# A change to a kernel

A Trainium2 kernel in raw Bass. Each change is traced through the code before it is run; then its result is given, and at the end why.

## The inputs

From the reference program:

~~~python
kernel_name = 'mk_gnn_resnorm_d1_gnn_r8_07de26'
~~~

The reference program's inputs, by name, type and shape:

~~~text
x: float32 [12500, 64]
src: int32 [400000]
dst: int32 [400000]
L0_gnn_w_lin: float32 [64, 64]
L0_gnn_b_lin: float32 [64]
L0_gnn_enc_in_w: float32 [64, 192]
L0_gnn_enc_in_b: float32 [192]
L0_gnn_enc_out_w: float32 [64, 64]
L0_gnn_enc_out_b: float32 [64]
L0_gnn_enc_ff_w: float32 [64, 64]
L0_gnn_enc_ff_b: float32 [64]
L0_gnn_pma_lin_w: float32 [64, 64]
L0_gnn_pma_lin_b: float32 [64]
L0_gnn_pma_seed: float32 [1, 64]
L0_gnn_pma_in_w: float32 [64, 192]
L0_gnn_pma_in_b: float32 [192]
L0_gnn_pma_out_w: float32 [64, 64]
L0_gnn_pma_out_b: float32 [64]
L0_gnn_pma_ff_w: float32 [64, 64]
L0_gnn_pma_ff_b: float32 [64]
L0_gnn_dec_in_w: float32 [64, 192]
L0_gnn_dec_in_b: float32 [192]
L0_gnn_dec_out_w: float32 [64, 64]
L0_gnn_dec_out_b: float32 [64]
L0_gnn_dec_ff_w: float32 [64, 64]
L0_gnn_dec_ff_b: float32 [64]
~~~

## The kernel

This version passes the check below. Parts that the changes do not touch are left out, as marked.

~~~python
from contextlib import ExitStack
import concourse.bass as bass
from concourse import mybir
ALU = mybir.AluOpType
ACT = mybir.ActivationFunctionType
F32 = mybir.dt.float32
I32 = mybir.dt.int32
BF16 = mybir.dt.bfloat16
AX_X = mybir.AxisListType.X
P = 128
D = 64
DEG = 32
QUADS = P // DEG
OCT = 8
PAIRS = OCT // 2
OCTS_PER_IT = P // (QUADS * OCT)
RING = 8
# ... lines 18 to 20 left out
SAMPLES = 1250
SAMPLE_TILES = 10
ROW = 3 * D
# ... lines 24 to 29 stand in the diff
L_NORM = 3
L_ATTEND = 4
# ... lines 32 to 44 left out
AT_SEARCH = -6
AT_STRETCH = -8
AT_SHIFT = -4
AT_ROWS = -15
class Step:
    def __init__(self, group, at, octets):
        self.group, self.at, self.looped, self.octets = group, at, not isinstance(group, int), octets
# ... lines 52 to 54 left out
    def batch(self, lag):
        return self.group * (PERIOD // 2) + (self.at - lag) // 2
    def iteration(self, lag):
# ... lines 58 to 63 stand in the diff
        return self.looped or 0 <= self.at - lag < self.octets
    def has_batch(self, lag):
        return (self.at - lag) % 2 == 0 and (self.looped or 0 <= self.at - lag < self.octets)
    def has_iteration(self, lag):
        return (self.at - lag) % 4 == 0 and (self.looped or 0 <= self.at - lag < self.octets)
def wait(eng, sem, count):
    if isinstance(count, int) and count <= 0:
        return
    eng.wait_ge(sem, count)
def wait_apart(eng, sem, count, passed):
    if isinstance(count, int) and count <= 0:
        return
    eng.wait_ge(sem, count)
    if not isinstance(count, int):
        eng.sem_inc(passed, 1)
def gnn_kernel(nc, a, out):
    x, src, dst = a["x"], a["src"], a["dst"]
    w = {k[len("L0_gnn_"):]: v for k, v in a.items() if k.startswith("L0_gnn_")}
    N, E = x.shape[0], src.shape[0]
    ITS = -(-N // P)
    NPAD = ITS * P
# ... lines 85 to 90 stand in the diff
    assert x.shape[1] == D and SAMPLES * STRIDE == E and STRIDE % DEG == 0 and WIN < 512 and ITS % 2 == 0
    SAMPLE_ROWS = SAMPLES // SAMPLE_TILES
    assert (SAMPLES - 1) // 16 * 16 == SAMPLES - 2 and ITS - (CHUNKS - 1) * CHUNK == 2 and CHUNKS > STAGED
# ... lines 94 to 99 stand in the diff
        return min(max(-(-N // QUADS) - octet * OCT, 0), OCT)
    LOOP_FROM = L_Y + 1
    GROUPS = (OCTETS - LOOP_FROM) // PERIOD - 1
    LOOP_TO = LOOP_FROM + PERIOD * GROUPS
    END = OCTETS + L_Y
    EARLY = (LOOP_TO - 1 - L_Y) // OCTS_PER_IT + 1
    NORM_PARTS = 7
    PARTS = [(EARLY * i // NORM_PARTS, EARLY * (i + 1) // NORM_PARTS) for i in range(NORM_PARTS)] + [(EARLY, ITS)]
    assert LOOP_TO + 1 + 2 * NORM_PARTS < END
    with ExitStack() as ctx:
        def sb(name, shape, dt=F32):
            return ctx.enter_context(nc.sbuf_tensor(name, shape, dt))
        def sem(name):
            return ctx.enter_context(nc.semaphore(name))
        win_table = nc.dram_tensor("win_table", (SAMPLES, 2 * WIN), I32).ap()
        table = nc.dram_tensor("node_table", (N, ROW), F32).ap()
        gathered = sb("gathered", [P, RING, OCT * ROW])
        probs_diag = sb("probs_diag", [P, 2, 2 * OCT, P])
        qT = sb("qT", [P, 4, 512])
        hT = sb("hT", [P, RING, 512])
        h_apart = sb("h_apart", [P, 2, PAIRS, QUADS, 2, DEG])
        h2 = sb("h2", [P, 2, 512])
        xb = sb("xb", [P, 2, 512])
# ... lines 123 to 129 stand in the diff
        share = sb("share", [P, 16])
        idx = sb("idx", [P, 4, DEG], I32)
        count_turned = sb("count_turned", [P, DEG])
        count_slot = sb("count_slot", [P, ITS * DEG])
        rows = sb("rows", [P, ITS, D])
# ... lines 135 to 141 left out
        pool_part = sb("pool_part", [P, 512])
# ... lines 143 to 152 left out
        ident = sb("ident", [P, P])
# ... lines 154 to 157 left out
        iota_j = sb("iota_j", [P, DEG])
# ... lines 159 to 162 left out
        wtab = sb("wtab", [P, ROW])
# ... lines 164 to 181 left out
        samples = sb("samples", [P, SAMPLES])
        sample_i = sb("sample_i", [SAMPLE_ROWS, SAMPLE_TILES], I32)
# ... lines 184 to 205 stand in the diff
        ps_slots = ps_scores.rearrange("p o (t j) -> p o t j", j=DEG)
        ps_iota = ps[:, B_S, 256:256 + DEG]
# ... lines 208 to 211 left out
        ps_samples = psf[:, 5 * 512:5 * 512 + SAMPLES]
# ... lines 213 to 215 left out
        w_tab = sem("w_tab")
        w_tab_pe = sem("w_tab_pe")
        samples_in = sem("samples_in")
        samples_ps = sem("samples_ps")
        samples_sb = sem("samples_sb")
        table_in = sem("table_in")
        out_done = sem("out_done")
        pool_cst = sem("pool_cst")
        pool_zero = sem("pool_zero")
        dve_zero = sem("dve_zero")
        parts_zero = sem("parts_zero")
        dve_chain = sem("dve_chain")
        prep = sem("prep")
# ... lines 229 to 233 left out
        x_turned = sem("x_turned")
        x_copied = sem("x_copied")
# ... lines 236 to 245 stand in the diff
        shifted = sem("shifted")
        count_ok = sem("count_ok")
        counts_read = sem("counts_read")
        g_in = [sem(f"g_in{i}") for i in range(RING)]
        idx_ready = sem("idx_ready")
# ... lines 251 to 299 left out
        ln_inv = sem("ln_inv")
        ln_shifted = sem("ln_shifted")
# ... lines 302 to 307 stand in the diff
            with eng.Fori(0, GROUPS) as group:
                for k in range(PERIOD):
                    body(Step(group, LOOP_FROM + k, OCTETS))
# ... lines 311 to 313 left out
        def vec(name, lo=0, hi=D):
# ... lines 315 to 347 left out
        POOL_CONSTS = 4
        X_PARTS = [(0, 12), (12, 32), (32, 52), (52, 76), (76, FULL)]
        def part_of(m):
            return sum(1 for lo, _ in X_PARTS if lo <= m) - 1 if m < FULL else len(X_PARTS)
        def by_partition(t):
            return t[0:FULL * P].rearrange("(p m) d -> p m d", m=FULL)
        @block.sync
        def _(sp):
            sp.dma_start(sample_i[:, :], dst.rearrange("(p k n) -> p k n", k=SAMPLE_TILES, n=STRIDE)[:, :, 0],
                         allow_slow_non_contiguous=True).then_inc(samples_in, 16)
            sp.wait_ge(dve_zero, 1)
            sp.dma_start(rows[0:LAST, FULL, :], x[N - LAST:N, :]).then_inc(x_in[len(X_PARTS)], 16)
            for i, (lo, hi) in enumerate(X_PARTS):
# ... lines 361 to 380 stand in the diff
                             bass.AP(tensor=edges.tensor, offset=0, ap=[[STRIDE, whole], [1, WIN]])
                             ).then_inc(table_in, 16)
                sp.dma_start(win_table[whole:SAMPLES, c * WIN:(c + 1) * WIN],
# ... lines 384 to 386 left out
            for part, (lo, end) in enumerate(PARTS):
                sp.wait_ge(normed, part + 1)
                hi = min(end, ITS - 1)
                sp.dma_start(by_partition(out)[:, lo:hi, :], rows[:, lo:hi, :]).then_inc(out_done, 16)
                stores += 1
                if end == ITS:
                    sp.dma_start(out[N - LAST:N, :], rows[0:LAST, ITS - 1, :]).then_inc(out_done, 16)
# ... lines 394 to 396 left out
        def _(pool):
            nc.gpsimd.iota(node_i[:, 0:FULL], [[1, FULL]], 0, QUADS * FULL).then_inc(pool_cst, 1)
            nc.gpsimd.iota(node_i[:, FULL:ITS], [[1, 1]], FULL * P, QUADS).then_inc(pool_cst, 1)
            nc.gpsimd.iota(iota_ji[:, :], [[1, DEG]], 0, 0).then_inc(pool_cst, 1)
            nc.gpsimd.memset(ident[:, :], 0.0).then_inc(pool_zero, 1)
            pool.wait_ge(pool_zero, 1)
            def one_where_zero(view, pattern, base, mult=1):
                nc.gpsimd.affine_select(out=view, in_=view, compare_op=ALU.not_equal, fill=1.0, base=base,
                                        pattern=pattern, channel_multiplier=mult).then_inc(pool_cst, 1)
            one_where_zero(ident[:, :], [[-1, P]], 0)
            def gather_windows(u, buffer, at):
                wait_apart(pool, win_idx_ready, u - (DIRECT - 1), pool_passed)
                pool.indirect_dma_start(
                    out=windows[:, buffer, 0:2 * WIN], out_offset=None, in_=win_table,
                    in_offset=bass.IndirectOffsetOnAxis(ap=win_idx[:, at:at + 1], axis=0)).then_inc(win_in[buffer], 16)
            def gather_direct(u):
# ... lines 413 to 433 stand in the diff
                        pool.wait_ge(table_in, 64)
                    at = s.slot(AT_STRETCH, PERIOD) // OCTS_PER_IT
                    gather_windows(s.iteration(AT_STRETCH), at % 2, at)
# ... lines 437 to 442 stand in the diff
                        out=gathered[:, s.slot(0, RING), t * ROW:(t + 1) * ROW], out_offset=None, in_=table,
                        in_offset=bass.IndirectOffsetOnAxis(
                            ap=idx[:, first // DEG, first % DEG + t:first % DEG + t + 1], axis=0),
                    ).then_inc(g_in[s.slot(0, RING)], 16)
# ... lines 447 to 500 stand in the diff
            pe.transpose(ps[0:D, 3, 3 * D:4 * D], d_in[:, 2 * D:3 * D], ident[0:D, 0:D]).then_inc(prep_pe, 1)
            pe.matmul(ps[0:D, 4, 0:1], p_in[:, 0:D], c_("seed"), start=True, stop=True).then_inc(prep_pe, 1)
            pe.matmul(ps[0:D, 4, 1:2], wraw[:, 0:D], c_("b_lin"), start=True, stop=True).then_inc(prep_pe, 1)
            pe.matmul(ps[0:D, 4, 2:3], wraw[:, 2 * D:3 * D], c_("b_lin"), start=True, stop=True).then_inc(prep_pe, 1)
            pe.wait_ge(prep, 1)
            pe.matmul(ps[:, 6, D:D + 1], both(wkT2_), c_("bq1"), start=True, stop=True).then_inc(prep_pe, 1)
            pe.matmul(ps[:, 6, 3 * D:3 * D + 1], both(wo2), c_("bv1"), start=True, stop=True).then_inc(prep_pe, 1)
            pe.matmul(ps[:, 6, 3 * D + 1:3 * D + 2], both(wkT2), c_("qs"), start=True, stop=True).then_inc(prep_pe, 1)
            pe.matmul(ps[:, 6, 3 * D + 2:3 * D + 3], both(wide), c_("bk2"), start=True, stop=True).then_inc(prep_pe, 1)
# ... lines 510 to 512 left out
                      ).then_inc(prep_pe, 1)
            pe.matmul(ps[0:D, 7, 0:D], wv23[:, 0, :], mats["p_out"][:, :], start=True, stop=True).then_inc(prep_pe, 1)
# ... lines 515 to 520 stand in the diff
                    mm = pe.transpose(ps[:, bank, p * P:(p + 1) * P],
                                      gathered[:, s.slot(0, RING), lo:lo + 2 * ROW - 2:3], ident[:, :])
                return mm
            def step(s):
                if s.has(L_ATTEND):
# ... lines 526 to 528 left out
                    for p in range(PAIRS):
                        for h in range(2):
                            lo = (2 * p + h) * ROW + 2
                            mm = pe.matmul(ps[D * h:D * h + D, B_AV, p * P:(p + 1) * P],
# ... lines 533 to 546 left out
                if s.has(L_BACK):
# ... lines 548 to 552 left out
                    for p in range(PAIRS):
                        mm = pe.transpose(ps[:, B_HX, p * P:(p + 1) * P],
                                          xp[:, s.slot(L_BACK, 2), p * P:(p + 1) * P], ident[:, :])
                    mm.then_inc(back_ps, 1)
                    c = s.slot(L_BACK, OCTS_PER_IT)
                    if c == 0:
                        wait(pe, s2_sb, s.iteration(L_BACK))
                    for p in range(PAIRS):
                        mm = pe.matmul(ps_seed[DEG * c:DEG * c + DEG, :], seed_u[:, 6 - 2 * p:38 - 2 * p],
                                       xp[:, s.slot(L_BACK, 2), p * P:(p + 1) * P],
                                       start=(p == 0), stop=(p == PAIRS - 1))
                    mm.then_inc(seed_ps, 1)
# ... lines 565 to 572 stand in the diff
                    wait(pe, h2_sb, s.octet(L_FF - 1))
                    pe.matmul(ps[:, B_FF, :], ff_diag[:, :], h2[:, s.slot(L_FF, 2), :], start=True, stop=True
# ... lines 575 to 581 left out
                if s.has_iteration(L_POOL):
                    wait(pe, weights2_ok, s.iteration(L_POOL) + 1)
                    wait(pe, y_ok, s.iteration(L_POOL))
                    wait(pe, back_sb, s.octet(L_POOL - OCTS_PER_IT))
                    for c in range(OCTS_PER_IT):
                        mm = pe.matmul(ps[DEG * c:DEG * c + DEG, B_POOL, :],
# ... lines 588 to 594 left out
                if s.has_iteration(L_OUT):
                    if s.has_iteration(L_WEIGHTS):
                        wait(pe, weights2_ok, s.iteration(L_WEIGHTS) + 1)
# ... lines 598 to 602 left out
                if s.has_batch(L_SCORES):
                    wait(pe, p_norm, s.batch(L_SCORES))
                    wait(pe, q_sb, s.octet(L_SCORES - 2))
                    wait_apart(pe, h_parted, s.octet(L_SCORES - 2) * 2, pe_passed)
# ... lines 607 to 613 stand in the diff
                        for p in range(PAIRS):
                            for q in range(QUADS):
                                lo = p * P + DEG * q
                                mm = pe.matmul(
# ... lines 618 to 621 left out
                    mm.then_inc(s_ps, 1)
            def fin_op(s, lag, ready, out_, lhs, rhs):
                wait_apart(pe, ready, s.iteration(lag) + 1, pe_passed)
                if rhs is ident:
                    mm = pe.transpose(out_, lhs[:, :], rhs[0:lhs.shape[0], 0:lhs.shape[0]])
                else:
                    mm = pe.matmul(out_, lhs[:, :], rhs[:, :], start=True, stop=True)
                mm.then_inc(fin_ps, 1)
            steps(pe, step)
        @block.scalar
        def _(act):
            def copy(o, i):
# ... lines 634 to 654 stand in the diff
                    nc.scalar.activation(hid1[:, :], ps_fin[0:D, :], ACT.Identity, bias=c_("b1")).then_inc(hid1_ok, 1)
                if s.has_iteration(L_OUT):
                    wait(act, fin_ps, s.iteration(L_OUT) * 6 + 4)
                    nc.scalar.activation(hid2[:, :], ps_fin[0:D, :], ACT.Identity, bias=c_("b3")).then_inc(hid2_ok, 1)
                if s.has_iteration(L_SEED_T):
                    wait(act, s2_diff, s.iteration(L_SEED_T) + 1)
                    nc.scalar.activation(scores2[:, :], scores2[:, :], ACT.Exp).then_inc(p2_exp, 1)
                if s.has_iteration(L_DEC1):
                    wait(act, fin_ps, s.iteration(L_DEC1) * 6 + 1)
                    copy(pooledT[:, :], ps_fin[0:D, :]).then_inc(pooledT_ok, 1)
# ... lines 665 to 668 left out
                if s.has(0):
# ... lines 670 to 679 left out
                    wait(act, h2_sb, s.octet(RING - 1))
                    copy(hT[:, s.slot(0, RING), :], ps[:, B_HX, :]).then_inc(h_sb, 1)
# ... lines 682 to 686 left out
                if s.has_batch(L_SOFTMAX):
                    wait(act, s_diff, s.batch(L_SOFTMAX) + 1)
# ... lines 689 to 695 stand in the diff
                                     ).then_inc(ln_std, 1)
            steps(act, step)
            deviation(EARLY, ITS, 2)
        @block.vector
        def _(dve):
            V = nc.vector
            chained = [0]
            def link(ins):
                chained[0] += 1
                ins.then_inc(dve_chain, 1)
                dve.wait_ge(dve_chain, chained[0])
# ... lines 707 to 720 stand in the diff
                                       float(-(QUADS * DEG - 1) * FULL * q), None, ALU.add)
            link(last)
            for q in range(QUADS):
                last = V.tensor_scalar(node_f[DEG * q:DEG * q + DEG, FULL:ITS], node_i[DEG * q:DEG * q + DEG, FULL:ITS],
# ... lines 725 to 733 left out
            def weights_done(ins, n):
                ins.then_inc(w_tab, 1)
                dve.wait_ge(w_tab, n)
            dve.wait_ge(w_first, 16 * len(FIRST_LOADS))
            V.tensor_copy(wtab[:, 1:ROW:3], wlin[:, :])
            dve.wait_ge(w_tab_pe, 2)
            V.tensor_copy(wlinT, ps[0:D, 3, 0:D])
            V.tensor_copy(wkT2_[:, 1, :], ps[0:D, 3, D:2 * D])
            weights_done(V.tensor_copy(wkT2_[:, 0, :], ps[0:D, 3, D:2 * D]), 1)
            dve.wait_ge(w_tab_pe, 4)
            for i in range(2):
# ... lines 745 to 765 stand in the diff
                dve.wait_ge(sampled, count)
            def rows_of(u, at):
                count_rows(u, at, u + 1)
                V.tensor_scalar(win_idx[:, at:at + 1], win_row[:, at:at + 1], -1.0, None, ALU.add).then_inc(win_idx_ready, 1)
            def elements_of(u):
                count_rows(u, u % 2, u + 1)
                V.tensor_scalar(win_first[:, u:u + 1], win_row[:, u % 2:u % 2 + 1], -1.0, float(STRIDE), ALU.add, ALU.mult
                                ).then_inc(win_first_ok, 1)
# ... lines 774 to 787 stand in the diff
                V.tensor_scalar(flags[1][:, :], dst_win, node, None, ALU.is_lt, ALU.add, accum_out=below[:, :]
                                ).then_inc(found, 1)
                V.tensor_scalar(flags[2][:, :], dst_win, node, None, ALU.is_le, ALU.add, accum_out=upto[:, :]
                                ).then_inc(found, 1)
                dve.wait_ge(found, u * 2 + 2)
                V.tensor_copy(below_i[:, :], below[:, :]).then_inc(found_int, 1)
                V.tensor_scalar(count[:, h, :], upto[:, :], below[:, :], float(DEG), ALU.subtract, ALU.min
                                ).then_inc(found_int, 1)
                dve.wait_ge(found_int, u * 2 + 2)
                V.tensor_tensor(below_bits[:, :], below_i[:, :].broadcast_to((P, BITS)), bit_of[:, :], ALU.bitwise_and
                                ).then_inc(bits_ok, 1)
                V.tensor_scalar(count_quad[:, h, :], quad_of[:, :], count[:, h, :], None, ALU.mult).then_inc(count_ok, 1)
                V.transpose(count_turned[:, :], count[:, h, :].broadcast_to((P, DEG))).then_inc(bits_ok, 1)
                wait_apart(dve, bits_ok, u * 2 + 2, dve_passed)
                V.tensor_copy(count_slot[:, bass.ds(u * DEG, DEG)], count_turned[:, :])
            def shift(u, buffer, bits):
                src_win = windows[:, buffer, WIN:2 * WIN + DEG]
                for b in bits:
                    far = min((1 << b) - 1, WIN - (1 << b)) + DEG
                    V.copy_predicated(src_win[:, 0:far], below_bits[:, b:b + 1].broadcast_to((P, far)),
                                      src_win[:, 1 << b:(1 << b) + far]).then_inc(shifted, 1)
                    wait_apart(dve, shifted, u * BITS + (BITS - b), dve_passed)
            def index_of(buffer, at):
# ... lines 811 to 844 stand in the diff
                V.tensor_copy(t, mats["enc_out"][:, :])
            for i in range(2):
# ... lines 847 to 862 left out
            link(V.tensor_tensor(c_("b1"), c_("b1"), c_("seed"), ALU.add))
            for t, n in ((ff_diag, P), (mats["p_ff"], D), (mats["d_ff"], D)):
# ... lines 865 to 873 stand in the diff
                if s.has_batch(L_SOFTMAX):
                    n = s.batch(L_SOFTMAX)
                    dve.wait_ge(s_ps, n + 1)
                    V.tensor_tensor(
                        empty[:, :].rearrange("p (o t j) -> p o t j", o=2, j=DEG),
                        ps_iota.unsqueeze(1).unsqueeze(1).broadcast_to((P, 2, OCT, DEG)),
                        count_slot[:, bass.ds(n * 16, 16)].rearrange("p (o t) -> p o t", o=2).unsqueeze(3).broadcast_to(
                            (P, 2, OCT, DEG)), ALU.is_ge).then_inc(mask_ok, 1)
# ... lines 882 to 938 left out
                part = -1 if s.looped else s.at - (LOOP_TO + 1)
                if part == 0:
                    moments(0, EARLY, 0)
                part = part // 2 - 1 if part % 2 == 0 and part // 2 <= NORM_PARTS else -1
# ... lines 943 to 990 left out
                if s.has_iteration(L_POOL):
                    m = s.iteration(L_POOL)
                    dve.wait_ge(pool_ps, m + 1)
                    V.tensor_tensor(pool_part[:, :].rearrange("p (t d) -> p t d", d=D),
                                    ps[:, B_POOL, :].rearrange("p (t d) -> p t d", d=D),
                                    tile_of[:, :].unsqueeze(2).broadcast_to((P, OCT, D)), ALU.mult
                                    ).then_inc(pool_own, 1)
                    dve.wait_ge(pool_own, m + 1)
# ... lines 999 to 1017 stand in the diff
                for q in range(first, last):
                    lo = DEG * q
                    V.transpose(probs_diag[lo:lo + DEG, s.slot(L_NORM, 4) // 2, :, lo:lo + DEG],
                                pr[lo:lo + DEG, :].rearrange("p (t j) -> p t j", j=DEG)).then_inc(p_diag, 1)
            def out_rows(s):
                m = s.iteration(L_OUT)
                if s.has_iteration(L_WEIGHTS):
                    dve.wait_ge(seedT_ps, s.iteration(L_WEIGHTS) + 1)
# ... lines 1026 to 1044 left out
            def moments(lo, hi, before):
                dve.wait_ge(stats_ok, hi)
                mean, half, var = (lnv[:, i, lo:hi] for i in range(3))
# ... lines 1048 to 1057 left out
            def by_row(part, i):
                lo, hi = PARTS[part]
                return lnv[:, i, lo:hi].unsqueeze(2).broadcast_to((P, hi - lo, D))
            def norm_shift(part):
                lo, hi = PARTS[part]
                if lo in (0, EARLY):
                    first, last = (0, EARLY) if lo == 0 else (EARLY, ITS)
# ... lines 1065 to 1068 left out
            def norm_scale(part):
                lo, hi = PARTS[part]
# ... lines 1071 to 1092 left out
~~~

## The check

Each version is built for the chip and then run in the instruction-level simulator with its race detector on. The run must end, and the outputs must be finite and agree with the reference within bounds. A version can fail by a data race, a semaphore race, a deadlock, NaN or inf, wrong values, a read of memory that it has not written, or a refusal by the build. The simulator fills memory that was never written with NaN and refuses most reads of bytes that still belong to an earlier tile.

## Change 1, to the kernel above

~~~diff
--- before.py
+++ after.py
@@ -24,6 +24,8 @@
 CHUNK = 4
 STAGED = 16
 DIRECT = 4
+FILLED = 3
+DIRECT_BUFFER = (0, 1, 2, 2)
 PERIOD = 16
 L_SCORES = 1
 L_SOFTMAX = 2
@@ -58,6 +60,8 @@
         return self.group * (PERIOD // 4) + (self.at - lag) // 4
     def round(self, lag):
         return self.group * (PERIOD // RING) + (self.at - lag) // RING
+    def period(self, lag):
+        return self.group + (self.at - lag) // PERIOD
     def slot(self, lag, n):
         return (self.at - lag) % n
     def has(self, lag):
@@ -85,6 +89,7 @@
     LAST = N - (ITS - 1) * P
     FULL = ITS - 1
     CHUNKS = -(-ITS // CHUNK)
+    FILLS = 2 * FILLED
     OCTETS = -(-N // (QUADS * OCT))
     STRIDE = E // SAMPLES
     WIN = STRIDE + DEG
@@ -94,6 +99,20 @@
     assert STAGED * CHUNK * ROW == RING * OCT * ROW
     BITS = 9
     SHIFTS = 6
+    FILL_AFTER = (13, 16, 19, 22)
+    ITEMS = [item for c in range(CHUNKS)
+             for item in [("chunk", c)] + [("fill", f) for f, at in enumerate(FILL_AFTER) if at == c]]
+    AHEAD = len(ITEMS)
+    ITEMS += [("fill", f) for f in range(len(FILL_AFTER), FILLS)]
+    def pairs_in(i):
+        kind, n = ITEMS[i]
+        return (min((n + 1) * CHUNK, ITS) - n * CHUNK) // 2 if kind == "chunk" else CHUNK // 2
+    def place_of(i):
+        kind, n = ITEMS[i]
+        return n if kind == "fill" or n < STAGED else STAGED // 2 + (n - STAGED) % (STAGED // 2)
+    def kept_from(i):
+        kind, n = ITEMS[i]
+        return n if kind == "fill" else n - STAGED // 2 if n >= STAGED else None
     def tiles_of(octet):
         if not isinstance(octet, int):
             return OCT
@@ -123,7 +142,7 @@
         xp = sb("xp", [P, 2, 512])
         xp_rows = sb("xp_rows", [P, RING, 512])
         empty = sb("empty", [P, 512])
-        consts = sb("consts", [P, 512])
+        consts = sb("consts", [P, 2 * P])
         probs = sb("probs", [P, 2, 512])
         top = sb("top", [P, 16])
         total = sb("total", [P, 16])
@@ -184,22 +203,23 @@
         sample_f = sb("sample_f", [SAMPLE_ROWS, SAMPLE_TILES])
         sample_diag = xp_rows[0:SAMPLE_ROWS, :, :].rearrange("p s n -> p (s n)")[
             :, 24 * D:24 * D + SAMPLES].rearrange("p (k r) -> p k r", k=SAMPLE_TILES)
-        ones = sb("ones", [SAMPLE_ROWS, P])
-        flags = [sb(f"flags{i}", [P, n]) for i, n in enumerate((SAMPLES, WIN, WIN))]
+        ones = pool_part[0:SAMPLE_ROWS, 0:P]
+        flags = [sb(f"flags{i}", [P, n], BF16) for i, n in enumerate((SAMPLES, WIN, WIN))]
         win_row = sb("win_row", [P, 4])
         win_idx = sb("win_idx", [P, 4], I32)
         win_first = sb("win_first", [P, DIRECT])
         win_elem = sb("win_elem", [P, DIRECT], I32)
-        windows = sb("windows", [P, 2, 2 * WIN + DEG], I32)
+        windows = sb("windows", [P, 3, 2 * WIN + DEG], I32)
         below = sb("below", [P, 1])
         below_i = sb("below_i", [P, 1], I32)
         upto = sb("upto", [P, 1])
         below_bits = sb("below_bits", [P, BITS], I32)
         bit_of = sb("bit_of", [P, BITS], I32)
-        count = sb("count", [P, 2, 1])
-        count_quad = sb("count_quad", [P, 2, QUADS])
+        count = sb("count", [P, 4, 1])
+        count_quad = sb("count_quad", [P, 4, QUADS])
         staged = gathered[:, :, :].rearrange("p s n -> p (s n)").rearrange("p (c n) -> p c n", c=STAGED)
         turned = qT[:, 0:2, 0:2 * P]
+        x_slots = hT[:, RING // 2:RING, :].rearrange("p s n -> p (s n)")
         ps = ctx.enter_context(nc.psum_tensor("ps", [P, 8, 512], F32))
         B_Q, B_HX, B_S, B_AV, B_FF, B_POOL, B_SEED = 0, 1, 2, 4, 5, 6, 7
         ps_scores = ps[:, B_S:B_S + 2, :].rearrange("p o n -> p (o n)").rearrange("p (o n) -> p o n", o=2)[:, :, 0:256]
@@ -236,10 +256,11 @@
         tab_ps = sem("tab_ps")
         tab_even = sem("tab_even")
         tab_odd = sem("tab_odd")
-        tab_out = [sem(f"tab_out{i}") for i in range(-(-CHUNKS // 8))]
+        tab_out = [sem(f"tab_out{i}") for i in range(-(-CHUNKS // 4))]
+        x_got = [sem(f"x_got{i}") for i in range(FILLS)]
         samples_read = sem("samples_read")
         x_in = [sem(f"x_in{i}") for i in range(6)]
-        win_in = [sem(f"win_in{i}") for i in range(2)]
+        win_in = [sem(f"win_in{i}") for i in range(3)]
         found = sem("found")
         found_int = sem("found_int")
         bits_ok = sem("bits_ok")
@@ -302,6 +323,9 @@
         normed = sem("normed")
         pe_passed, pool_passed, dve_passed = sem("pe_passed"), sem("pool_passed"), sem("dve_passed")
         block = ctx.enter_context(nc.Block())
+        def gathers_of(s, lag, tiles):
+            first = 1 if s.slot(lag, RING) < FILLED else 0
+            return s.round(lag) * (16 * OCT) + (16 * tiles - 16 * OCT * first)
         def steps(eng, body):
             for t in range(LOOP_FROM):
                 body(Step(0, t, OCTETS))
@@ -361,20 +385,20 @@
                 sp.dma_start(rows[:, lo:hi, :], by_partition(x)[:, lo:hi, :]).then_inc(x_in[i], 16)
             sp.wait_ge(dve_zero, 2)
             later = WEIGHT_LOADS + DIAG_LOADS
-            for c in range(CHUNKS):
-                for d_, s_ in later[c::CHUNKS]:
+            for i, (kind, c) in enumerate(ITEMS):
+                if kind == "fill":
+                    continue
+                for d_, s_ in later[c:12 * len(later):12] if c < 12 else []:
                     sp.dma_start(d_, s_).then_inc(w_in, 16)
-                sp.wait_ge(tab_even, c + 1)
-                sp.wait_ge(tab_odd, c + 1)
+                sp.wait_ge(tab_even, i + 1)
+                sp.wait_ge(tab_odd, i + 1)
+                chunk = staged[:, place_of(i), :]
                 if c < CHUNKS - 1:
                     sp.dma_start(by_partition(table)[:, c * CHUNK:(c + 1) * CHUNK, :],
-                                 staged[:, c % STAGED, :].rearrange("p (m n) -> p m n", m=CHUNK)
-                                 ).then_inc(tab_out[c // 8], 16)
+                                 chunk.rearrange("p (m n) -> p m n", m=CHUNK)).then_inc(tab_out[c // 4], 16)
                 else:
-                    sp.dma_start(by_partition(table)[:, FULL - 1, :], staged[:, c % STAGED, 0:ROW]
-                                 ).then_inc(tab_out[c // 8], 16)
-                    sp.dma_start(table[N - LAST:N, :], staged[0:LAST, c % STAGED, ROW:2 * ROW]
-                                 ).then_inc(tab_out[c // 8], 16)
+                    sp.dma_start(by_partition(table)[:, FULL - 1, :], chunk[:, 0:ROW]).then_inc(tab_out[c // 4], 16)
+                    sp.dma_start(table[N - LAST:N, :], chunk[0:LAST, ROW:2 * ROW]).then_inc(tab_out[c // 4], 16)
             whole = (SAMPLES - 1) // 16 * 16
             for c, edges in enumerate((dst, src)):
                 sp.dma_start(win_table[0:whole, c * WIN:(c + 1) * WIN],
@@ -413,21 +437,27 @@
                 pool.wait_ge(win_elem_ready, u + 1)
                 for c, edges in enumerate((dst, src)):
                     pool.indirect_dma_start(
-                        out=windows[:, u % 2, c * WIN:(c + 1) * WIN], out_offset=None,
+                        out=windows[:, DIRECT_BUFFER[u], c * WIN:(c + 1) * WIN], out_offset=None,
                         in_=edges.rearrange("(n o) -> n o", o=1),
-                        in_offset=bass.IndirectOffsetOnAxis(ap=win_elem[:, u:u + 1], axis=0)).then_inc(win_in[u % 2], 16)
-            for u in range(2):
+                        in_offset=bass.IndirectOffsetOnAxis(ap=win_elem[:, u:u + 1], axis=0)).then_inc(win_in[DIRECT_BUFFER[u]], 16)
+            nc.gpsimd.memset(probs_diag[:, :, :, :], 0.0).then_inc(parts_zero, 1)
+            nc.gpsimd.memset(h_apart[:, :, :, :, :, :], 0.0).then_inc(parts_zero, 1)
+            for u in range(3):
                 gather_direct(u)
+            pool.wait_ge(idx_ready, 1)
+            for t in range(FILLED * OCT):
+                pool.indirect_dma_start(
+                    out=x_slots[:, t * D:(t + 1) * D], out_offset=None, in_=x,
+                    in_offset=bass.IndirectOffsetOnAxis(ap=idx[:, 0, t:t + 1], axis=0)).then_inc(x_got[t // CHUNK], 16)
             for i in range(len(tab_out)):
-                stored = 2 if i == len(tab_out) - 1 else 8
+                stored = 2 if i == len(tab_out) - 1 else 4
                 pool.wait_ge(tab_out[i], 16 * stored)
             def step(s):
                 if not s.has(0):
                     return
-                if not s.looped and s.at in (0, 12 + AT_STRETCH):
-                    u = 2 + (s.at > 0)
-                    pool.wait_ge(idx_ready, u - 1)
-                    gather_direct(u)
+                if not s.looped and s.at == 12 + AT_STRETCH:
+                    pool.wait_ge(idx_ready, 3)
+                    gather_direct(3)
                 if s.has_iteration(AT_STRETCH) and (s.looped or s.at >= 16 + AT_STRETCH):
                     wait_apart(pool, idx_ready, s.iteration(AT_STRETCH) - 1, pool_passed)
                     if not s.looped and s.at == 16 + AT_STRETCH:
@@ -437,6 +467,8 @@
                 wait_apart(pool, av_ps, s.octet(RING - 1), pool_passed)
                 if s.has_iteration(0):
                     wait_apart(pool, idx_ready, s.iteration(0) + 1, pool_passed)
+                if not s.looped and s.at < FILLED:
+                    return
                 first = s.slot(0, PERIOD) * OCT
                 for t in range(tiles_of(s.octet(0))):
                     pool.indirect_dma_start(
@@ -447,54 +479,64 @@
             steps(pool, step)
         @block.tensor
         def _(pe):
+            flat = sample_diag[:, :, :].rearrange("p k r -> p (k r)")
+            def spread(lo, hi):
+                pe.matmul(ps_samples[:, lo:hi], ones, flat[:, lo:hi], start=True, stop=True).then_inc(samples_ps, 1)
+            def both(t):
+                return t.rearrange("p a b -> p (a b)")
+            pe.wait_ge(samples_sb, 1)
+            spread(0, 512)
             pe.wait_ge(w_first, 16 * len(FIRST_LOADS))
             pe.wait_ge(pool_cst, POOL_CONSTS)
             pe.transpose(ps[0:D, 3, 0:D], wlin[0:D, :], ident[0:D, 0:D]).then_inc(w_tab_pe, 1)
             pe.transpose(ps[0:D, 3, D:2 * D], wraw[:, D:2 * D], ident[0:D, 0:D]).then_inc(w_tab_pe, 1)
+            spread(512, 1024)
             pe.wait_ge(w_tab, 1)
             pe.matmul(ps[0:D, 4, 0:D], wraw[:, 0:D], wlinT, start=True, stop=True).then_inc(w_tab_pe, 1)
             pe.matmul(ps[0:D, 4, D:2 * D], wraw[:, 2 * D:3 * D], wlinT, start=True, stop=True).then_inc(w_tab_pe, 1)
+            spread(1024, SAMPLES)
             pe.wait_ge(w_tab, 2)
-            def both(t):
-                return t.rearrange("p a b -> p (a b)")
             pe.matmul(ps[:, 3, 2 * D:3 * D], both(wqT2), wkT2_[:, 0, :], start=True, stop=True).then_inc(w_tab_pe, 1)
             pe.matmul(ps[:, 3, 3 * D:4 * D], both(wvT2), mats["enc_out"][:, :], start=True, stop=True
                       ).then_inc(w_tab_pe, 1)
-            pe.wait_ge(samples_sb, 1)
-            flat = sample_diag[:, :, :].rearrange("p k r -> p (k r)")
-            for lo in range(0, SAMPLES, 512):
-                hi = min(lo + 512, SAMPLES)
-                pe.matmul(ps_samples[:, lo:hi], ones[:, :], flat[:, lo:hi], start=True, stop=True
-                          ).then_inc(samples_ps, 1)
-            def turn_x(c):
-                last = min((c + 1) * CHUNK, ITS)
-                for i in sorted({part_of(m) for m in range(c * CHUNK, last)}):
-                    pe.wait_ge(x_in[i], 16)
-                wait(pe, x_copied, c - 1)
-                for k in range((last - c * CHUNK) // 2):
-                    m = c * CHUNK + 2 * k
-                    mm = pe.transpose(ps[:, c % 2, k * P:(k + 1) * P],
-                                      rows[:, m:m + 2, :].rearrange("p m d -> p (m d)"), ident[:, :])
+            def turn_x(i):
+                kind, n = ITEMS[i]
+                wait(pe, x_copied, i - 1)
+                if kind == "fill":
+                    pe.wait_ge(x_got[n], 16 * CHUNK)
+                    for k in range(CHUNK // 2):
+                        lo = (CHUNK * n + 2 * k) * D
+                        mm = pe.transpose(ps[:, i % 2, k * P:(k + 1) * P], x_slots[:, lo:lo + 2 * D], ident[:, :])
+                else:
+                    last = min((n + 1) * CHUNK, ITS)
+                    for part in sorted({part_of(m) for m in range(n * CHUNK, last)}):
+                        pe.wait_ge(x_in[part], 16)
+                    for k in range((last - n * CHUNK) // 2):
+                        m = n * CHUNK + 2 * k
+                        mm = pe.transpose(ps[:, i % 2, k * P:(k + 1) * P],
+                                          rows[:, m:m + 2, :].rearrange("p m d -> p (m d)"), ident[:, :])
                 mm.then_inc(x_turned, 1)
-            turn_x(0)
-            for c in range(CHUNKS):
-                if c + 1 < CHUNKS:
-                    turn_x(c + 1)
-                if c == 0:
-                    pe.wait_ge(w_tab, 3)
-                pe.wait_ge(x_copied, c + 1)
-                wait(pe, tab_even, c - 1)
-                wait(pe, tab_odd, c - 1)
-                if c == 1:
-                    pe.wait_ge(samples_read, 1)
-                for k in range((min((c + 1) * CHUNK, ITS) - c * CHUNK) // 2):
-                    for h in range(2):
-                        mm = pe.matmul(ps[:, 4 + c % 2 - 2 * h, k * ROW:(k + 1) * ROW],
-                                       turned[D * h:D * h + D, c % 2, k * P:(k + 1) * P],
-                                       wtab[D * h:D * h + D, :], start=True, stop=True)
-                mm.then_inc(tab_ps, 1)
-            pe.wait_ge(tab_even, CHUNKS)
-            pe.wait_ge(tab_odd, CHUNKS)
+            def rows_made(lo, hi):
+                turn_x(lo)
+                for i in range(lo, hi):
+                    if i + 1 < hi:
+                        turn_x(i + 1)
+                    if i == 0:
+                        pe.wait_ge(w_tab, 3)
+                    pe.wait_ge(x_copied, i + 1)
+                    wait(pe, tab_even, i - 1)
+                    wait(pe, tab_odd, i - 1)
+                    if i == 1:
+                        pe.wait_ge(samples_read, 1)
+                    for k in range(pairs_in(i)):
+                        for h in range(2):
+                            mm = pe.matmul(ps[:, 4 + i % 2 - 2 * h, k * ROW:(k + 1) * ROW],
+                                           turned[D * h:D * h + D, i % 2, k * P:(k + 1) * P],
+                                           wtab[D * h:D * h + D, :], start=True, stop=True)
+                    mm.then_inc(tab_ps, 1)
+            rows_made(0, AHEAD)
+            pe.wait_ge(tab_even, AHEAD)
+            pe.wait_ge(tab_odd, AHEAD)
             pe.wait_ge(w_in, ALL_WEIGHTS)
             pe.transpose(ps[0:D, 3, D:2 * D], p_in[:, D:2 * D], ident[0:D, 0:D]).then_inc(prep_pe, 1)
             pe.transpose(ps[0:D, 3, 2 * D:3 * D], p_in[:, 2 * D:3 * D], ident[0:D, 0:D]).then_inc(prep_pe, 1)
@@ -515,6 +557,9 @@
             pe.matmul(ps[0:D, 7, D:2 * D], wv23[:, 1, :], mats["d_out"][:, :], start=True, stop=True
                       ).then_inc(prep_pe, 1)
             pe.wait_ge(prep, 2)
+            rows_made(AHEAD, len(ITEMS))
+            pe.wait_ge(tab_even, len(ITEMS))
+            pe.wait_ge(prep, 3)
             def turn(s, c, bank):
                 for p in range(PAIRS):
                     lo = 2 * p * ROW + c
@@ -565,8 +610,12 @@
                 if s.has(0):
                     wait(pe, q_sb, s.octet(0))
                     landed = tiles_of(s.octet(0))
-                    if landed:
-                        pe.wait_ge(g_in[s.slot(0, RING)], s.round(0) * (16 * OCT) + 16 * landed)
+                    if not s.looped and s.at < FILLED:
+                        filled = ITEMS.index(("fill", 2 * s.at + 1)) + 1
+                        pe.wait_ge(tab_even, filled)
+                        pe.wait_ge(tab_odd, filled)
+                    elif landed:
+                        pe.wait_ge(g_in[s.slot(0, RING)], gathers_of(s, 0, landed))
                     turn(s, 0, B_Q).then_inc(q_ps, 1)
                 if s.has(L_FF):
                     wait(pe, xp_sb, s.octet(L_FF))
@@ -607,7 +656,7 @@
                     if s.has_iteration(L_SCORES):
                         m = s.iteration(L_SCORES)
                         wait_apart(pe, count_ok, m + 1, pe_passed)
-                        par = s.slot(L_SCORES, RING) // OCTS_PER_IT
+                        par = s.slot(L_SCORES, PERIOD) // OCTS_PER_IT
                         pe.matmul(ps_counts[:, 0:QUADS], fold, count_quad[:, par, :], start=True, stop=True)
                         pe.matmul(ps_counts[:, QUADS:QUADS + 1], pool_perm, count[:, par, :], start=True, stop=True)
                     for o in range(2):
@@ -634,21 +683,24 @@
                 return nc.scalar.activation(o, i, ACT.Copy)
             for d_, s_ in FIRST_LOADS:
                 act.dma_start(d_, s_).then_inc(w_first, 16)
-            def turned_x(c):
-                width = P * (min((c + 1) * CHUNK, ITS) - c * CHUNK) // 2
-                act.wait_ge(x_turned, c + 1)
-                wait(act, tab_ps, c - 1)
-                copy(turned[:, c % 2, 0:width], ps[:, c % 2, 0:width]).then_inc(x_copied, 1)
-            turned_x(0)
-            for c in range(CHUNKS):
-                if c + 1 < CHUNKS:
-                    turned_x(c + 1)
-                pairs = (min((c + 1) * CHUNK, ITS) - c * CHUNK) // 2
-                act.wait_ge(tab_ps, c + 1)
-                if c >= STAGED:
-                    act.wait_ge(tab_out[(c - STAGED) // 8], 16 * 8)
-                copy(staged[:, c % STAGED, :].rearrange("p (k h n) -> p k h n", k=2, h=2)[:, 0:pairs, 0, :],
-                     ps[:, 4 + c % 2, 0:pairs * ROW].rearrange("p (k n) -> p k n", k=pairs)).then_inc(tab_even, 1)
+            def turned_x(i):
+                width = P * pairs_in(i)
+                act.wait_ge(x_turned, i + 1)
+                wait(act, tab_ps, i - 1)
+                copy(turned[:, i % 2, 0:width], ps[:, i % 2, 0:width]).then_inc(x_copied, 1)
+            def rows_even(lo, hi):
+                turned_x(lo)
+                for i in range(lo, hi):
+                    if i + 1 < hi:
+                        turned_x(i + 1)
+                    act.wait_ge(tab_ps, i + 1)
+                    if kept_from(i) is not None:
+                        act.wait_ge(tab_out[kept_from(i) // 4], 16 * 4)
+                    copy(staged[:, place_of(i), :].rearrange("p (k h n) -> p k h n", k=2, h=2)[:, 0:pairs_in(i), 0, :],
+                         ps[:, 4 + i % 2, 0:pairs_in(i) * ROW].rearrange("p (k n) -> p k n", k=pairs_in(i))
+                         ).then_inc(tab_even, 1)
+            rows_even(0, AHEAD)
+            rows_even(AHEAD, len(ITEMS))
             def step(s):
                 if s.has_iteration(L_DEC2):
                     wait(act, fin_ps, s.iteration(L_DEC2) * 6 + 2)
@@ -689,7 +741,7 @@
                     nc.scalar.activation(ps_scores, ps_scores, ACT.Exp).then_inc(p_exp, 1)
                 if not s.looped and s.at == LOOP_TO + 2:
                     deviation(0, EARLY, 1)
-            act.wait_ge(parts_zero, 1)
+            act.wait_ge(parts_zero, 2)
             def deviation(lo, hi, n):
                 act.wait_ge(ln_ok, 5 * n)
                 nc.scalar.activation(lnv[:, 3, lo:hi], lnv[:, 2, lo:hi], ACT.Sqrt, bias=eps[:, 0:1], scale=1.0
@@ -707,14 +759,21 @@
             V.memset(rows[:, FULL, :], 0.0).then_inc(dve_zero, 1)
             V.memset(ff_diag[:, :], 0.0)
             V.memset(pma_diag[:, :], 0.0).then_inc(dve_zero, 1)
-            V.memset(ones[:, :], 1.0)
+            V.memset(ones, 1.0)
+            dve.wait_ge(pool_cst, POOL_CONSTS)
+            dve.wait_ge(samples_in, 16)
+            link(V.tensor_copy(sample_f[:, :], sample_i[:, :]))
+            V.tensor_tensor(sample_diag[:, :, :],
+                            ident[0:SAMPLE_ROWS, 0:SAMPLE_ROWS].unsqueeze(1).broadcast_to(
+                                (SAMPLE_ROWS, SAMPLE_TILES, SAMPLE_ROWS)),
+                            sample_f[:, :].unsqueeze(2).broadcast_to((SAMPLE_ROWS, SAMPLE_TILES, SAMPLE_ROWS)),
+                            ALU.mult).then_inc(samples_sb, 1)
             V.memset(consts[:, :], 0.0)
             V.memset(windows[:, :, 2 * WIN:2 * WIN + DEG], 0)
             for b in range(BITS):
                 V.memset(bit_of[:, b:b + 1], 1 << b)
             V.memset(seed_u[:, :], 0.0)
             V.memset(eps[:, :], EPS)
-            dve.wait_ge(pool_cst, POOL_CONSTS)
             V.tensor_copy(iota_j[:, :], iota_ji[:, :])
             for q in range(QUADS):
                 last = V.tensor_scalar(node_f[DEG * q:DEG * q + DEG, :], node_i[DEG * q:DEG * q + DEG, :],
@@ -745,21 +804,14 @@
                 V.tensor_copy(wqT2[:, i, :], ps[0:D, 4, 0:D])
                 last = V.tensor_copy(wvT2[:, i, :], ps[0:D, 4, D:2 * D])
             weights_done(last, 2)
-            dve.wait_ge(w_tab_pe, 6)
-            V.tensor_scalar(wtab[:, 0:ROW:3], ps[:, 3, 2 * D:3 * D], D ** -0.5, None, ALU.mult)
-            weights_done(V.tensor_copy(wtab[:, 2:ROW:3], ps[:, 3, 3 * D:4 * D]), 3)
-            dve.wait_ge(samples_in, 16)
-            link(V.tensor_copy(sample_f[:, :], sample_i[:, :]))
-            V.tensor_tensor(sample_diag[:, :, :],
-                            ident[0:SAMPLE_ROWS, 0:SAMPLE_ROWS].unsqueeze(1).broadcast_to(
-                                (SAMPLE_ROWS, SAMPLE_TILES, SAMPLE_ROWS)),
-                            sample_f[:, :].unsqueeze(2).broadcast_to((SAMPLE_ROWS, SAMPLE_TILES, SAMPLE_ROWS)),
-                            ALU.mult).then_inc(samples_sb, 1)
             dve.wait_ge(samples_ps, 3)
             last = V.tensor_copy(samples[:, :], ps_samples)
             last.then_inc(samples_read, 1)
             dve.wait_ge(samples_read, 1)
             link(V.memset(samples[:, 0:1], -1.0))
+            dve.wait_ge(w_tab_pe, 6)
+            V.tensor_scalar(wtab[:, 0:ROW:3], ps[:, 3, 2 * D:3 * D], D ** -0.5, None, ALU.mult)
+            weights_done(V.tensor_copy(wtab[:, 2:ROW:3], ps[:, 3, 3 * D:4 * D]), 3)
             def count_rows(u, h, count):
                 V.tensor_scalar(flags[0][:, :], samples[:, :], node_f[:, bass.ds(u, 1)], None, ALU.is_lt, ALU.add,
                                 accum_out=win_row[:, h:h + 1]).then_inc(sampled, 1)
@@ -774,14 +826,17 @@
                 dve.wait_ge(win_first_ok, u + 1)
                 V.tensor_scalar(win_elem[:, u:u + 1], win_first[:, u:u + 1], float(E - WIN), None, ALU.min
                                 ).then_inc(win_elem_ready, 1)
-            def landed(u, half):
-                direct = 2 if not isinstance(half, int) else min(half + 1, 2)
-                dve.wait_ge(win_in[u], half * 16 + (16 + 16 * direct))
-            def search(u, h, buffer, at):
-                count_edges(u, h, buffer)
-                shift(u, buffer, range(BITS - 1, SHIFTS - 1, -1))
-                shift(u, buffer, range(SHIFTS - 1, -1, -1))
-                index_of(buffer, at)
+            def direct_landed(u):
+                b = DIRECT_BUFFER[u]
+                dve.wait_ge(win_in[b], 32 * DIRECT_BUFFER[0:u + 1].count(b))
+            def landed(s):
+                u = s.iteration(AT_SEARCH)
+                if not s.looped and u < DIRECT:
+                    direct_landed(u)
+                    return DIRECT_BUFFER[u]
+                b = s.slot(AT_SEARCH, RING) // OCTS_PER_IT
+                dve.wait_ge(win_in[b], s.round(AT_SEARCH) * 16 + (32 * DIRECT_BUFFER.count(b) - 16))
+                return b
             def count_edges(u, h, buffer):
                 dst_win = windows[:, buffer, 0:WIN]
                 node = node_f[:, bass.ds(u, 1)]
@@ -811,34 +866,33 @@
                 src_win = windows[:, buffer, WIN:2 * WIN + DEG]
                 V.transpose(idx[:, at, :], src_win[:, 0:DEG]).then_inc(idx_ready, 1)
             elements_of(0)
-            def table_odd(c):
-                pairs = (min((c + 1) * CHUNK, ITS) - c * CHUNK) // 2
-                dve.wait_ge(tab_ps, c + 1)
-                if c >= STAGED:
-                    dve.wait_ge(tab_out[(c - STAGED) // 8], 16 * 8)
-                V.tensor_copy(staged[:, c % STAGED, :].rearrange("p (k h n) -> p k h n", k=2, h=2)[:, 0:pairs, 1, :],
-                              ps[:, 2 + c % 2, 0:pairs * ROW].rearrange("p (k n) -> p k n", k=pairs)
+            def table_odd(i):
+                dve.wait_ge(tab_ps, i + 1)
+                if kept_from(i) is not None:
+                    dve.wait_ge(tab_out[kept_from(i) // 4], 16 * 4)
+                V.tensor_copy(staged[:, place_of(i), :].rearrange("p (k h n) -> p k h n", k=2, h=2)[:, 0:pairs_in(i), 1, :],
+                              ps[:, 2 + i % 2, 0:pairs_in(i) * ROW].rearrange("p (k n) -> p k n", k=pairs_in(i))
                               ).then_inc(tab_odd, 1)
-            for c in range(CHUNKS):
-                table_odd(c)
-                if c in (2, 4, 6):
-                    elements_of(c // 2)
-                if c == 8:
-                    landed(0, 0)
-                    search(0, 0, 0, 0)
-                if c == 12:
-                    landed(1, 0)
-                    search(1, 1, 1, 1)
-                if c == 16:
-                    V.memset(probs_diag[:, :, :, :], 0.0)
-                if c == 18:
-                    V.memset(h_apart[:, :, :, :, :, :], 0.0).then_inc(parts_zero, 1)
+            for i in range(AHEAD):
+                table_odd(i)
+                if i in (1, 3, 10):
+                    elements_of((1, 3, 10).index(i) + 1)
+                if i in (6, 12, 18):
+                    u = i // 6 - 1
+                    direct_landed(u)
+                    count_edges(u, u, u)
+                if i in (7, 13, 19):
+                    u = i // 6 - 1
+                    shift(u, u, range(BITS - 1, SHIFTS - 1, -1))
+                if i in (8, 14, 20):
+                    u = i // 6 - 1
+                    shift(u, u, range(SHIFTS - 1, -1, -1))
+                    index_of(u, u)
             marked = [0]
             def mark(ins):
                 marked[0] += 1
                 ins.then_inc(prep, 1)
                 dve.wait_ge(prep, marked[0])
-            V.tensor_copy(ps_iota, iota_j[:, :])
             dve.wait_ge(w_in, ALL_WEIGHTS)
             dve.wait_ge(prep_pe, 6)
             for t in (wo2[:, 0, :], wo2[:, 1, :]):
@@ -865,9 +919,15 @@
                 V.tensor_tensor(t[:, :], t[:, :], ident[0:n, 0:n], ALU.add)
             V.tensor_copy(mats["wvo2"][:, :], ps[0:D, 7, 0:D])
             mark(V.tensor_tensor(mats["wvo3"][:, :], ps[0:D, 7, D:2 * D], ident[0:D, 0:D], ALU.add))
+            for i in range(AHEAD, len(ITEMS)):
+                table_odd(i)
+            dve.wait_ge(tab_odd, len(ITEMS))
+            mark(V.tensor_copy(ps_iota, iota_j[:, :]))
+            dve.wait_ge(parts_zero, 2)
             def by_slot(ap):
                 return ap.rearrange("p (t j) -> p t j", j=DEG)
             iota_slots = iota_j[:, :].unsqueeze(1).broadcast_to((P, 2, DEG))
+            searched = [0]
             def step(s):
                 if s.has_iteration(L_Y):
                     y_rows(s)
@@ -999,19 +1059,18 @@
                     wait(dve, fin_ps, m * 6 - 5 if s.looped or m > 0 else 0)
                     V.tensor_reduce(pooled[:, :], pool_part[:, :].rearrange("p (t d) -> p d t", d=D), AX_X, ALU.add
                                     ).then_inc(pooled_ok, 1)
-                if s.has_iteration(AT_SEARCH) and (s.looped or s.at >= 8 + AT_SEARCH):
+                if s.has_iteration(AT_SEARCH) and (s.looped or s.at >= 12 + AT_SEARCH):
                     u = s.iteration(AT_SEARCH)
-                    par = s.slot(AT_SEARCH, RING) // OCTS_PER_IT
-                    landed(par, s.round(AT_SEARCH))
-                    count_edges(u, par, par)
-                    shift(u, par, range(BITS - 1, SHIFTS - 1, -1))
-                if s.has_iteration(AT_SHIFT) and (s.looped or s.at >= 8 + AT_SHIFT):
-                    par = s.slot(AT_SHIFT, RING) // OCTS_PER_IT
-                    shift(s.iteration(AT_SHIFT), par, range(SHIFTS - 1, -1, -1))
+                    par = s.slot(AT_SEARCH, PERIOD) // OCTS_PER_IT
+                    searched[0] = landed(s)
+                    count_edges(u, par, searched[0])
+                    shift(u, searched[0], range(BITS - 1, SHIFTS - 1, -1))
+                if s.has_iteration(AT_SHIFT) and (s.looped or s.at >= 12 + AT_SHIFT):
+                    shift(s.iteration(AT_SHIFT), searched[0], range(SHIFTS - 1, -1, -1))
                     for lag in (12, 11, 10, 9):
                         if s.has(lag):
-                            dve.wait_ge(g_in[s.slot(lag, RING)], s.round(lag) * (16 * OCT) + 16 * OCT)
-                    index_of(par, s.slot(AT_SHIFT, PERIOD) // OCTS_PER_IT)
+                            wait(dve, g_in[s.slot(lag, RING)], gathers_of(s, lag, OCT))
+                    index_of(searched[0], s.slot(AT_SHIFT, PERIOD) // OCTS_PER_IT)
                 if s.has_iteration(AT_ROWS) and (s.looped or s.at >= 4 * DIRECT + AT_ROWS):
                     rows_of(s.iteration(AT_ROWS), s.slot(AT_ROWS, PERIOD) // OCTS_PER_IT)
             def to_diagonal(s, pr, first, last):
~~~

### Trace

1. Hunks in order.
- Constants FILLED, DIRECT_BUFFER; `period`, FILLS; ITEMS with `place_of`, `kept_from`.
- `consts` narrows to 256 columns; `ones` moves into `pool_part`; `flags` become BF16; `windows` gets 3 buffers; `count` and `count_quad` get 4 slots; `x_slots` is a view of `hT`.
- `tab_out` per 4 chunks, `x_got`, third `win_in`, `gathers_of`.
- SP: chunk stores by item, later loads over 12 chunks.
- Pool: two memsets, three direct gathers, 24 row gathers from `x`, no table gather for octets 0..2.
- PE: samples interleaved with weights, `rows_made` twice, `prep` 3.
- ACT: `rows_even`, `parts_zero` 2.
- DVE: samples early, searches 0..2 before the steps, `ps_iota` late, buffer carried in `searched`.

2. Sizes. The asserts and the old last group of `stored = 2` are consistent with 25 chunks, ITS = 98, and 25 % 4 = 1, so seven `tab_out` semaphores and a last one of 2 stores. If so, STRIDE = 320 and WIN = 352 fit too. The items are chunks 0..13 at 0..13, fill 0 at 14, fill 1 at 18, fill 2 at 22, fill 3 at 26, chunk 24 at 28; AHEAD = 29, then fills 4, 5 at 29, 30.

3. Is a staged place overwritten before its store? Chunk 16 goes to place 8 and waits `tab_out[2]` for 64; chunk 23 goes to 15, kept from 15, `tab_out[3]`; chunk 24 goes to place 8, kept from 16, `tab_out[4]`. Fill 0 takes place 0 after `tab_out[0]`, fill 5 place 5 after `tab_out[1]`. Each group is wholly stored by earlier items, and 64 is the full sum of four DMAs, which the Trainium skill's DMA page requires. Places are safe.

4. Do the fills hold the rows octets 0..2 need? A slot is 8 rows, a place 4, so fills 0,1 make slot 0, 2,3 slot 1, 4,5 slot 2. `idx[:, 0, t:t + 1]` for t = 0..23 equals the old `first // DEG` = 0, offsets 0, 8, 16. Fill n reads columns 4n*64 onward; 24*64 = 1536 of 2048 fits. The `(k h n)` layout matches. Values agree.

5. Cycle? Pool needs `win_elem_ready` 3, which DVE gives after item 3, then `idx_ready` 1, given after item 8. DVE at item 6 needs `win_in[0]` 32, already issued. PE needs `x_got[0]` at item 14. Pool waits for `tab_out` only after issuing all 24 gathers. PE's fills 4, 5 come after `prep` 2, and DVE does `table_odd(29)` after that mark. No cycle.

6. Window semaphores. Direct gathers bring `win_in[0]` 32, `win_in[1]` 32, `win_in[2]` 32 then 64. Gather 3 is issued at step 4 after `idx_ready` 3, so after DVE passed the wait for 32 and read buffer 2. u = 4 at step 10: slot(−6, 8)//4 = 0, round 2, wait 32 + 16 = 48; window gather 4 at step 8 uses buffer 0 and gives 48. u = 5: 48 on buffer 1. u = 6: 64. They match, with buffer reuse guarded by `idx_ready` u−1.

7. `searched[0]` is Python state across the loop edge. At a shift traced before any search in the body, it holds the pre-loop buffer. A period of 16 repeats buffers 0,1,0,1, so the value is the same for later groups, provided the prologue got past u = 3 at step 6. LOOP_FROM exceeds L_Y, and lag 12 waits are made in looped steps, so this holds on any sensible L_Y; the number is left out.

8. `g_in`. Octet 0 gives no increments on slot 0; octet 8 gives 128. `gathers_of` at round 1 gives 128 + 128 − 128 = 128. Slot 3 octet 3: 128. Step 12 waits lags 12..9: zeros skipped, then 128 for octet 3. Are the fill gathers' reads of `idx[:, 0]` ordered with the rewrite at step 12? `x_got` to PE, `tab_ps` 31 to DVE's `table_odd`: ordered.

9. `hT` aliasing: ACT writes slots 4..6 from step 4, after its own wait on `tab_ps` 31, behind PE's transposes of `x_slots`. Ordered.

10. PSUM. Samples are in banks 5, 6, 7; `spread(512, 1024)` writes bank 6 while DVE reads bank 3, and `spread(1024, SAMPLES)` bank 7 while DVE reads 4. Item 1 writes bank 5 after `samples_read`. Items 29, 30 use turn banks 1, 0 and row banks 5/3, 4/2. Item 30 covers bank 2 columns 0:384, over `ps_iota` at 256:288; the copy now follows `tab_odd` 31, and PE waits `prep` 3. PE waits `prep` 2 before item 29, after DVE's read of bank 7. No collision.

11. Counts. PE reads slot m % 4 via `s.slot(L_SCORES, PERIOD)`, DVE writes u % 4. Slot 0 is rewritten at step 10; PE read it at step 1, and DVE waited `s_ps` at step 2. Safe.

12. Does BF16 `flags` hurt? Elements are 0 or 1, exact; `accum_out` stays F32 and the Trainium skill states VectorE computes in FP32, so counts to 1250 are exact. The skill does not say whether a builder check looks at the elementwise output.

13. `ones` on 125 partitions: memset precedes `samples_sb`, and the first DVE write of `pool_part` in steps follows `samples_ps` 3. GpSimd memsets target SBUF; ACT and DVE both wait for `parts_zero` 2. Early aliases of `probs_diag` would be in left-out lines.

14. `later[c:12 * len(later):12]` covers every load once. Group c = 0 now includes entries 12 and 24 before any `tab_even` wait; `consts` is memset by DVE after `dve_zero`. Whether one targets `consts` is left out, as are its columns above 256.

15. Space: +2944 for windows, +40 for the counts, −3908 flags, −1024 consts, −512 ones: it shrinks.

16. Nothing printed fails. The riskiest new access is the fill into gathered slots 0..2 read by PE, closed by `pe.wait_ge(tab_even, filled)` and its odd twin. Residual risk is in the unseen load destinations and `consts` users. The forecast is a pass.

Verdict before the run: it passes the check (chance of passing: 77 in 100).

### Result

The version passed the check. It also gave the right result on a Trainium2 chip.

## Why change 1 passed

A near version failed with a data race:

~~~text
PsumBankConflict: PSUM bank conflict (core 0): PE WRITE(ps) and the earlier DVE READ(ps) both use PSUM bank 3, partitions 0-31, and nothing orders them: the earlier instruction is DVE instruction #146 and engine PE is only synchronized with DVE instructions through #145.
Prior Instruction I-7112 : DVE TensorCopy wait:S[tab_out1]>=64 out=[dt.float32@gathered_set+3264:[[12288, 128], [384, 2], [1, 192]]] in=[dt.float32@ps_set+1536:[[4096, 128], [1, 384]]]  update:S[tab_odd]++1
[cut]
~~~

From that version to this one (the hunks that bear on the fault; 6 others are left out):

~~~diff
--- before.py
+++ after.py
@@ -559,4 +559,6 @@
             pe.wait_ge(prep, 2)
             rows_made(AHEAD, len(ITEMS))
+            pe.wait_ge(tab_even, len(ITEMS))
+            pe.wait_ge(prep, 3)
             def turn(s, c, bank):
                 for p in range(PAIRS):
@@ -921,5 +923,5 @@
                 table_odd(i)
             dve.wait_ge(tab_odd, len(ITEMS))
-            V.tensor_copy(ps_iota, iota_j[:, :])
+            mark(V.tensor_copy(ps_iota, iota_j[:, :]))
             dve.wait_ge(parts_zero, 2)
             def by_slot(ap):
~~~

The place most easily broken is the hand-over from the table fills to the steps, in PSUM. Item 29 (fill 4) puts its odd rows in bank 2 + 29 % 2 = 3, and DVE copies them out in `table_odd(29)`.

The message fits exactly: offset 1536 is bank 3. Offset 3264 = 4·768 + 192 is the odd row of place 4. The wait is on `tab_out1`. That read makes `tab_odd` 30. Inside `rows_made`, PE's last odd wait is at item 30: `wait(pe, tab_odd, i - 1)`, which is 29. That wait reaches only `table_odd(28)`; the later DVE point that PE has is `pe.wait_ge(prep, 2)`, whose mark is DVE's last instruction before `table_odd(29)`. This matches "only synchronized with DVE instructions through #145", one before the read.

In step 0, PE waits only for `filled` = 19. The wait for 31 comes at step 2. The near version left bank 3 open to an earlier PE write. The message does not name that write; likely it is in the first steps.

Here DVE waits `dve.wait_ge(tab_odd, len(ITEMS))`, then runs `mark(V.tensor_copy(ps_iota, iota_j[:, :]))`. PE's `pe.wait_ge(prep, 3)` therefore covers both last odd copies and the iota write. `pe.wait_ge(tab_even, len(ITEMS))` covers ACT's copies.

The PSUM page of the Trainium skill gives the rule: two engines on one bank and quadrant must be ordered, by bank and not by address.

The trace in hindsight. The forecast was right. Step 10 decided it, though only in part: it placed items 29 and 30 in "row banks 5/3, 4/2" and cited `prep` 3, but argued only the `ps_iota` overlap in bank 2. It never stated that PE's last odd wait was 29, which leaves bank 3 open. Step 16 named another access as riskiest.

Step 7 is false in "provided the prologue got past u = 3 at step 6": its shift comes at step 8, since 8 + 4 = 12, so the prologue must reach past 8. The step also guessed L_Y.

Step 2 inferred the sizes. Step 13 left the early aliases of `probs_diag` open, and step 14 the load targets and `consts` users. The pass settles these for the tested input, as it does step 12's doubt about a builder check on `flags`.

To carry over. When a pipelined loop that waits for item i − 1 is split or moved before code that reuses its PSUM banks, count which reader's increment the producer has waited for after the last trip, separately for each reading engine.
